# A change to a kernel

A Trainium2 kernel in raw Bass. Each change is traced through the code before it is run; then its result is given, and at the end why.

## The inputs

From the reference program:

~~~python
kernel_name = 'mk_conv_attn_hybrid_d2_conv_nhwc384_r4_0fae6f'
~~~

The reference program's inputs, by name, type and shape:

~~~text
x: float32 [8, 32, 32, 96]
L0_conv_qkv_w: float32 [96, 288]
L0_conv_qkv_b: float32 [288]
L0_conv_proj_w: float32 [96, 96]
L0_conv_proj_b: float32 [96]
L0_conv_rel_pos_h: float32 [63, 16]
L0_conv_rel_pos_w: float32 [63, 16]
L1_attn_w_attn: float32 [96, 288]
L1_attn_w_proj: float32 [96, 96]
L1_ffn_gate_w: float32 [96, 4]
L1_ffn_gate_b: float32 [4]
L1_ffn_w1: float32 [4, 96, 384]
L1_ffn_b1: float32 [4, 384]
L1_ffn_w2: float32 [4, 384, 96]
L1_ffn_b2: float32 [4, 96]
~~~

## The kernel

This version passes the check below. Parts that the changes do not touch are left out, as marked.

~~~python
from contextlib import ExitStack
import concourse.bass as bass
from concourse import mybir
F32 = mybir.dt.float32
F32R = mybir.dt.float32r
BF16 = mybir.dt.bfloat16
ALU = mybir.AluOpType
ACT = mybir.ActivationFunctionType
AX = mybir.AxisListType.X
B, HS, WS, C = 8, 32, 32, 96
T = HS * WS
NH, HD = 6, 16
P = 128
NT = T // P
HALF = 512
NC = T // HALF
PAIRS = NH // 2
NE, HID = 4, 384
HJ = HID // P
GROUP = C // 32
SCALE = HD ** -0.5
BIG = 1.0e30
WIN = 2 * HS - 1
GN_EPS, LN_EPS, GATE_EPS = 1e-5, 1e-5, 1e-9
REL_STEP = 4
REL_FILLS = HS // (2 * REL_STEP)
ATT_FILLS = NH * NT
Q_SLOTS = (0, 0, 1, 1, 0, 2)
K_SLOTS = (0, 1, 0, 1, 2, 0)
C_ID, C_GRP, C_TIE, C_S1, C_S2, C_END = 0, 128, 224, 240, 241, 242
STAGES = ("p_gn", "p_qkv0", "gn", "attn1", "p_rel", "lead", "turn", "attn0", "qkv0", "attn0b", "norm", "mix")
LEAD = 8
QKV_AT = 2 * NT + 2
def max_cols(layer, t, kc):
    return max(0, min(HALF, (t + 1) * P - kc * HALF)) if layer else HALF
def max_steps(layer, heads):
    return [(h, t, kc) for h in heads for t in range(NT) for kc in range(NC) if max_cols(layer, t, kc)]
MAX_STEPS = {"attn0": max_steps(0, range(2, NH)), "attn1": max_steps(1, range(2, NH)), "lead": max_steps(0, range(2))}
PER_PAIR = [len(MAX_STEPS[s]) // (PAIRS - 1) for s in ("attn0", "attn1")]
LEAD_EARLY = 8
MAXES = [("max", i) for i in range(2 * NT)]
MIX = ([("up", 0), ("up", 1), ("rel", 0), ("down", 0), ("val0", 0), ("up", 2), ("down", 1), ("val0", 1), ("ln", 0), ("den", 0),
        ("rel", 1), ("up", 3), ("down", 2), ("up", 4), ("res", 0), ("down", 3), ("nrm", 0), ("rel", 2), ("up", 5), ("down", 4),
        ("up", 6), ("tr", 0), ("down", 5), ("rel", 3), ("up", 7), ("qk", 0), ("qk", 1), ("val", 0), ("lev", 0), ("val", 1),
        ("down", 6), ("up", 8), ("gate", 0), ("down", 7), ("back", 0), ("up", 9), ("down", 8), ("back", 1)]
       + MAXES[:2] + [("up", 10)] + MAXES[2:4] + [("down", 9)] + MAXES[4:6] + [("up", 11), ("back", 2)] + MAXES[6:8]
       + [("down", 10)] + MAXES[8:10] + [("down", 11)] + MAXES[10:12] + [("back", 3)] + MAXES[12:])
def there(stage, kind):
    if stage in ("p_gn", "p_qkv0", "p_rel"):
        return kind == "first"
    if stage in ("gn", "qkv0", "rel"):
        return kind in ("first", "second", "body")
    if stage in ("attn1", "turn", "norm", "a"):
        return kind != "first"
    return kind != "last"
def parts(kind):
    return [p for p in ("rel", "a", "next_mix") if there(p, kind)]
def part_of(what):
    return "a" if what[0] in ("up", "down", "back", "gate") else "rel" if what[0] in ("rel", "val0") else "next_mix"
def steps(stage, kind):
    return [x for x in MIX if part_of(x) in parts(kind)]
def fills(stage, kind):
    return [x for x in steps(stage, kind) if x[0] in ("up", "max", "res", "tr", "qk", "val", "val0")]
def by_act(what):
    return what[0] in ("up", "tr", "val", "val0")
_ATT = {"attn0": 1, "attn1": 1}
_PROJ = {"norm": 1, "next_mix": 1}
_DEN = {"turn": 1, "next_mix": 1}
_GN = {"p_gn": 1, "gn": 1}
_QKV0 = {"p_qkv0": 1, "qkv0": 1}
_LEVELS = {"p_qkv0": 2, "qkv0": 2, "next_mix": 2}
_NORMS = {**_GN, **_PROJ}
INCS = {
# ... lines 74 to 105 left out
START = 2
def kind_of(it):
    if it is None:
        return "first"
    return "body" if not isinstance(it, int) else {0: "second", B - 2: "pre"}.get(it, "last")
def incs(sem, stage, kind):
    table = INCS[sem]
    if stage == "mix":
        return sum(table.get(p, 0) for p in parts(kind))
    return table.get(stage, 0) if there(stage, kind) else 0
def before(sem, stage, kind):
    return sum(incs(sem, s, kind) for s in STAGES[:STAGES.index(stage)])
def total(sem, kind):
    return before(sem, "mix", kind) + incs(sem, "mix", kind)
PER = {s: total(s, "body") for s in INCS}
def upto(sem, it, stage, n):
    kind = kind_of(it)
    here = START + before(sem, stage, kind) + n
    if it is None:
        return here
    here += total(sem, "first")
    if kind == "second":
        return here
    if kind == "last":
        return here + total(sem, "second") + (B - 3) * PER[sem] + total(sem, "pre")
    return it * PER[sem] + (total(sem, "second") - PER[sem] + here)
def att_t(layer, n):
    return ("attn0b", n - QKV_AT) if layer == 0 and n >= QKV_AT else (f"attn{layer}", n)
def att_m(layer, p):
    return ("attn1", p) if layer else ("attn0", p - 1) if p else ("lead", 0)
def next_layer0(it):
    return kind_of(it) in ("first", "second", "body")
def next_lead(it):
    return kind_of(it) != "last"
def t_slot(stage, n):
    return n % 2
def s_bank(stage, n):
    return n % 2
def q_from(layer, kt):
    return kt * P if layer else 0
def build(nc, x_tok, x_t, consts, hots, masks, w_qkv0, b_qkv0, w_p0, b_p0, rel_h, rel_w, w_qkv1, w_p1, gate_w, gate_b,
          w1, b1, w2, b2, out):
    with ExitStack() as ctx:
        def sb(name, shape, dt=F32):
            return ctx.enter_context(nc.sbuf_tensor(name, shape, dt))
        def ps(name, shape):
            return ctx.enter_context(nc.psum_tensor(name, shape, F32))
        sems = {n: ctx.enter_context(nc.semaphore(n)) for n in INCS}
# ... lines 154 to 178 left out
        rel_lead, rel_full, rel_free = sems["rel_lead"], sems["rel_full"], sems["rel_free"]
# ... lines 180 to 190 left out
        gate_max_ready = sems["gate_max_ready"]
# ... lines 192 to 195 left out
        m_free = sems["m_free"]
        y_free = sems["y_free"]
        const_in = ctx.enter_context(nc.semaphore("const_in"))
        setup = ctx.enter_context(nc.semaphore("setup"))
        first_x = ctx.enter_context(nc.semaphore("first_x"))
# ... lines 201 to 223 left out
        split = sb("split", [C, 2, 3, T], BF16)
# ... lines 225 to 227 left out
        qa = sb("qa", [P, NH, T], BF16)
        ka = sb("ka", [P, NH, T], BF16)
        qb = sb("qb", [C + 1, NH, T], F32R)
# ... lines 231 to 260 left out
        scr = nc.dram_tensor("scr", [C, 2, 3, T], BF16).ap()
        scr32 = nc.dram_tensor("scr32", [C, 4, T], F32).ap()
        scr_d = scr.rearrange("(h d) s l t -> d s l h t", d=HD)
        scr1 = nc.dram_tensor("scr1", [C, 2, 3, T], BF16).ap()
# ... lines 265 to 278 left out
        def _(sp):
# ... lines 280 to 283 left out
            def fill_slots(dst, src_d, s, slots, heads, done):
                for n, l in enumerate(slots):
                    sp.dma_start(dst[n * HD:(n + 1) * HD, heads, :], src_d[:, s, l, heads]).then_inc(done, 16)
            def gather(it, layer, p):
                sp.wait_ge(o_free, upto("o_free", it, f"attn{layer}", p + 1))
                for hh in range(2):
                    for c in range(NC):
                        h, j = 2 * p + hh, 32 * (2 * hh + c)
                        rows, cols = slice(h * HD, (h + 1) * HD), slice(c * HALF, (c + 1) * HALF)
                        sp.dma_start(au[rows, cols], ot[j:j + HD, p, :]).then_inc(au_in, 16)
                        sp.dma_start(lb[rows, cols], ot[j + HD:j + 2 * HD, p, :]).then_inc(au_in, 16)
            def spill_levels(it, st):
                sp.wait_ge(lvl3, upto("lvl3", it, st, 1))
                sp.dma_start(scr[:, 0], split[:, 0]).then_inc(spill_q, 16)
                sp.wait_ge(lvl3, upto("lvl3", it, st, 2))
                sp.dma_start(scr[:, 1], split[:, 1]).then_inc(spill_k, 16)
                sp.wait_ge(spill_q, upto("spill_q", it, st, 16))
                fill_slots(qr, scr_d, 0, Q_SLOTS, slice(0, NH), qr_in)
            def spill_wide(it, st):
                sp.wait_ge(wide3, upto("wide3", it, st, 1))
                sp.dma_start(scr32[:, 0:2], qb_raw[0:C, 0:2, :]).then_inc(spill_q, 16)
                sp.wait_ge(wide3, upto("wide3", it, st, 2))
                sp.dma_start(scr32[:, 2:4], qb_raw[0:C, 2:4, :]).then_inc(spill_k, 16)
                sp.wait_ge(spill_q, upto("spill_q", it, st, 32))
                sp.wait_ge(spill_k, upto("spill_k", it, st, 32))
            def operands0(heads):
                fill_slots(qa, scr_d, 0, Q_SLOTS[:4], heads, ab_in)
                fill_slots(ka, scr_d, 1, K_SLOTS[:4], heads, ab_in)
                for n in range(2):
                    rows = slice(64 + n * HD, 64 + (n + 1) * HD)
                    sp.dma_start(qb_raw[rows, heads, :], scr32_d[:, n, heads]).then_inc(ab_in, 16)
                    sp.dma_start(kb_raw[rows, heads, :], scr32_d[:, 3 - n, heads]).then_inc(ab_in, 16)
            def slots1(it):
                sp.wait_ge(lvl3, upto("lvl3", it, "mix", 1))
                sp.dma_start(scr1[:, 0], split[:, 0]).then_inc(spill_q, 16)
                sp.wait_ge(lvl3_k1, upto("lvl3_k1", it, "mix", 1))
                sp.dma_start(scr1[:, 1], split[:, 1]).then_inc(spill_k, 16)
                sp.wait_ge(spill_q, upto("spill_q", it, "mix", 16))
                fill_slots(qr, scr1_d, 0, Q_SLOTS, slice(0, 2), l1_first)
                sp.wait_ge(spill_k, upto("spill_k", it, "mix", 16))
                fill_slots(kr, scr1_d, 1, K_SLOTS, slice(0, 2), l1_first)
                fill_slots(qr, scr1_d, 0, Q_SLOTS, slice(2, NH), l1_in)
                fill_slots(kr, scr1_d, 1, K_SLOTS, slice(2, NH), l1_in)
            def load_x(row):
                sp.dma_start(xg[0:C, :], x_t[row]).then_inc(xt_in, 16)
            def attention1(it):
                if next_layer0(it):
                    load_x(it + 2)
                for p in range(PAIRS):
                    gather(it, 1, p)
            def attention0(it, row):
                sp.wait_ge(t_free, upto("t_free", it, "attn0", 0))
                sp.dma_start(x0[:, :, :], x_tok[row]).then_inc(x0_in, 16)
                gather(it, 0, 0)
                if next_layer0(it):
# ... lines 339 to 346 left out
                slots1(it)
            def store(it, row):
                sp.wait_ge(y_free, upto("y_free", it, "mix", NE))
                sp.dma_start(out[row], x2[:, :, :]).then_inc(out_done, 16)
            sp.wait_ge(setup, n_setup)
            sp.dma_start(xg[0:C, :], x_t[0]).then_inc(first_x, 16)
# ... lines 353 to 374 left out
        def _(pe):
            mm = nc.tensor.matmul
            def take_t(it, stage, n):
                pe.wait_ge(t_free, upto("t_free", it, stage, n - 1))
                return psT[:, t_slot(stage, n), :]
            def take_mixed(it, stage, what):
# ... lines 381 to 388 left out
                return psT[:, t_slot(stage, n), :]
            def qk(layer, o, s):
                k, w, x = C + 1 - layer, wqkv[layer], (xg, xnt)[layer]
                for c in range(NC):
                    last = mm(o[0:C, c * HALF:(c + 1) * HALF], w[0:k, s * C:(s + 1) * C],
                              x[0:k, c * HALF:(c + 1) * HALF], start=True, stop=True)
                last.then_inc(t_full, 1)
            def val(layer, o, half):
                k, w, x = C + 1 - layer, wqkv[layer], (xg, xnt)[layer]
                for i in range(4):
                    t = 4 * half + i
                    last = mm(o[:, i * C:(i + 1) * C], x[0:k, t * P:(t + 1) * P], w[0:k, 2 * C:3 * C],
                              start=True, stop=True)
                last.then_inc(t_full, 1)
            def bias(it, stage, g):
                pe.wait_ge(rel_free, upto("rel_free", it, stage, g))
                o = psOM[:, :, :].rearrange("p b f -> p (b f)")
                q_cols = qr[0:C, :, :].rearrange("c h (a b) -> c h a b", b=WS)
                for i in range(REL_STEP):
                    for u in range(2):
                        r = REL_STEP * (2 * g + u) + i
                        window = slice(HS - 1 - r, 2 * HS - 1 - r)
                        j = 2 * HS * u
                        mm(o[j:j + HS, 256 * i:256 * i + NH * WS], relt[:, 0, window], qr[0:C, :, r * WS:(r + 1) * WS],
                           start=True, stop=True)
                        last = mm(o[j + HS:j + 2 * HS, 256 * i:256 * i + NH * HS], relt[:, 1, window],
                                  q_cols[:, :, :, r], start=True, stop=True)
                last.then_inc(rel_full, 1)
# ... lines 417 to 438 left out
            def attention(it, layer):
# ... lines 440 to 484 left out
                for p in range(PAIRS):
# ... lines 486 to 492 left out
                    def between():
                        points[0] += 1
                        until = min(len(ahead), len(ahead) * points[0] // (5 * (NT - 2)))
                        for stage, fill in ahead[sent[0]:until]:
                            if stage == "lead" and fill == 0:
                                pe.wait_ge(ab_in, upto("ab_in", it, "lead", 0))
                            max_scores(it, stage, fill)
                        sent[0] = until
# ... lines 501 to 533 left out
            def tr_norm(it):
                pe.wait_ge(xn_tok_ready, upto("xn_tok_ready", it, "norm", 1))
                for b in range(NC):
                    pe.wait_ge(s_free, upto("s_free", it, "norm", b + 1))
                    for i in range(4):
                        last = mm(psS[0:C, b, i * P:(i + 1) * P], xn_tok[:, 4 * b + i, :], ident, is_transpose=True,
                                  start=True, stop=True)
                    last.then_inc(s_full, 1)
            def res(it, stage, layer):
                k = C + 1 - layer
                pe.wait_ge(att_ready, upto("att_ready", it, stage, 1))
                o = take_mixed(it, stage, ("res", layer))
                for t in range(NT):
                    a = (t // 4) * HALF + (t % 4) * C
                    last = mm(o[:, a:a + C], att[0:k, t * P:(t + 1) * P], wp[layer][0:k, :], start=True, stop=True)
                last.then_inc(t_full, 1)
            def tr(it, stage, layer):
                pe.wait_ge(xn_tok_ready, upto("xn_tok_ready", it, stage, 1))
                o = take_mixed(it, stage, ("tr", layer))
                for t in range(NT):
                    last = mm(o[0:C, t * P:(t + 1) * P], xn_tok[:, t, :], ident, is_transpose=True, start=True,
                              stop=True)
                last.then_inc(t_full, 1)
            def gate_scores(it):
                pe.wait_ge(s_free, upto("s_free", it, "mix", 0))
                pe.wait_ge(m_free, upto("m_free", it, "mix", 0))
                pe.wait_ge(rel_free, upto("rel_free", it, "mix", incs("rel_free", "mix", kind_of(it))))
                for t in range(NT):
                    last = mm(psM[:, t * NE:(t + 1) * NE], xf[:, t * P:(t + 1) * P], gw[:, :], start=True, stop=True)
                last.then_inc(m_full, 1)
            def up(it, stage, n):
                if n == 0:
                    pe.wait_ge(s_free, upto("s_free", it, stage, 0))
                o, (x, j) = take_mixed(it, stage, ("up", n)), divmod(n, HJ)
                a = x * HID + j * P
                for c in range(NC):
                    last = mm(o[:, c * HALF:(c + 1) * HALF], w1s[:, a:a + P], xf[:, c * HALF:(c + 1) * HALF],
                              start=True, stop=True)
                last.then_inc(t_full, 1)
            def down(it, stage, n):
                x, j = divmod(n, HJ)
                if j == 0:
# ... lines 576 to 586 left out
            def back(it, stage, x):
                i = x
                pe.wait_ge(s_free, upto("s_free", it, stage, 2 * i + 2))
                pe.wait_ge(y_free, upto("y_free", it, stage, i))
                if i == 0:
                    pe.wait_ge(m_free, upto("m_free", it, stage, 1))
                    pe.wait_ge(o_free, upto("o_free", it, stage, 0))
                for t in range(NT):
                    last = mm(psOM[:, t // 4, (t % 4) * C:(t % 4 + 1) * C], yts[x % 2][:, t * P:(t + 1) * P],
                              ident[0:C, 0:C], is_transpose=True, start=True, stop=True)
                last.then_inc(y_full, 1)
            def first_maxima(it, stage, i):
                o, (h, t) = take_mixed(it, stage, ("max", i)), divmod(i, NT)
                q, k, rows, layer = qr, kr, C, 1
# ... lines 601 to 611 left out
            def mix(it):
                for what, n in steps("mix", kind_of(it)):
                    if what == "gate":
                        gate_scores(it)
                    elif what == "val0":
                        val(0, take_mixed(it, "mix", (what, n)), n)
                    elif what == "rel":
                        if n == 0:
                            pe.wait_ge(qr_in, upto("qr_in", it, "mix", 0))
                            pe.wait_ge(o_free, upto("o_free", it, "mix", 0))
                            pe.wait_ge(m_free, upto("m_free", it, "mix", 0))
                        bias(it, "mix", n)
                    elif what == "up":
                        up(it, "mix", n)
                    elif what == "down":
                        down(it, "mix", n)
                    elif what == "back":
                        back(it, "mix", n)
                    elif what == "res":
                        res(it, "mix", n)
                    elif what == "tr":
                        tr(it, "mix", n)
                    elif what == "qk":
                        if n == 0:
                            fs = fills("mix", kind_of(it))
                            written = len([f for f in fs[:fs.index(("tr", 0)) + 1] if by_act(f)])
                            pe.wait_ge(ta_free, upto("ta_free", it, "mix", written))
                        qk(1, take_mixed(it, "mix", ("qk", n)), n)
                    elif what == "val":
                        val(1, take_mixed(it, "mix", ("val", n)), n)
                    elif what == "max":
                        if n == 0:
                            pe.wait_ge(l1_first, upto("l1_first", it, "mix", 192))
                        first_maxima(it, "mix", n)
            def group_means(it, st):
                pe.wait_ge(gstat, upto("gstat", it, st, 1))
                mm(psM[0:C, 256:258], group, gst[:, :], start=True, stop=True).then_inc(gsum_full, 1)
            def next_qkv(it, st):
                pe.wait_ge(xnt_gn, upto("xnt_gn", it, "gn" if st == "qkv0" else "p_gn", 1))
                for s in range(2):
                    qk(0, take_t(it, st, s), s)
                if st == "p_qkv0":
                    for b in range(2):
                        val(0, take_t(it, st, 2 + b), b)
                    pe.wait_ge(ta_free, upto("ta_free", it, st, 2))
            def prologue():
                group_means(None, "p_gn")
                next_qkv(None, "p_qkv0")
                pe.wait_ge(qr_in, upto("qr_in", None, "p_rel", 0))
                for g in range(REL_FILLS):
                    bias(None, "p_rel", g)
                group_means(None, "gn")
                pe.wait_ge(ab_in, upto("ab_in", None, "lead", 0))
                pe.wait_ge(rel_free, upto("rel_free", None, "lead", 0))
                for fill in range(len(MAX_STEPS["lead"])):
                    max_scores(None, "lead", fill)
                transpose_max(None, 0, 0)
# ... lines 669 to 686 left out
            mix(B - 1)
        def rel_views(dst, base, g, u):
            j = 2 * HS * u
            o = psOM[j:j + 2 * HS, :, :].rearrange("p b (i r) -> p (b i) r", r=256)[:, :, 0:NH * HS]
            r = slice(REL_STEP * (2 * g + u), REL_STEP * (2 * g + u + 1))
            return ((dst[base:base + HS].rearrange("p h (a b) -> p a h b", b=WS)[:, r],
                     o[0:HS].rearrange("p i (h b) -> p i h b", h=NH)),
                    (dst[base + HS:base + 2 * HS].rearrange("p h (a b) -> p h a b", b=WS)[:, :, :, r],
                     o[HS:2 * HS].rearrange("p i (h a) -> p h a i", h=NH)))
        @block.scalar
        def _(act):
            A = nc.scalar.activation
            def rstd_guess(it, stage, v, lnv, y):
                act.wait_ge(var_ready, upto("var_ready", it, stage, 1))
                A(lnv, v, ACT.Ln).then_inc(ln_var, 1)
                act.wait_ge(ln_var, upto("ln_var", it, stage, 1))
                A(y, lnv, ACT.Exp, scale=-0.5).then_inc(rs0, 1)
            def exp_table():
                nc.scalar.preload_act_table_set("natural_log_exp_and_others")
            def levels_a(it, stage, layer, s):
                n = s if layer == 0 else fills(stage, kind_of(it)).index(("qk", s))
                if s == 0:
                    act.wait_ge(spill_q, upto("spill_q", it, stage, 0))
                    act.wait_ge(spill_k, upto("spill_k", it, stage, 0))
                act.wait_ge(t_full, upto("t_full", it, stage, n + 1))
                A(split[:, s, 0, :], psT[0:C, t_slot(stage, n), :], ACT.Copy, scale=(1.0, SCALE)[s]).then_inc(lvl1, 1)
            def keep_values(it, stage, layer, b):
                n = 2 + b if stage == "p_qkv0" else fills(stage, kind_of(it)).index(("val" if layer else "val0", b))
                act.wait_ge(t_full, upto("t_full", it, stage, n + 1))
                A(vs[layer][:, 4 * b:4 * b + 4, :, 0:HD],
                  psT[:, t_slot(stage, n), 0:4 * C].rearrange("p (t h d) -> p t h d", t=4, h=NH),
                  ACT.Copy).then_inc(ta_free, 1)
            def levels_b(it, stage, layer, s):
                if stage == "qkv0":
                    act.wait_ge(r_free, upto("r_free", it, stage, s + 1))
                else:
                    freed = s + 1
                    if layer == 1:
                        fs = fills(stage, kind_of(it))
                        freed = len([f for f in fs[:fs.index(("qk", s)) + 1] if not by_act(f)])
                    act.wait_ge(t_free, upto("t_free", it, stage, freed))
                A(split[:, s, 1, :], res_of[s][0:C, :], ACT.Copy).then_inc(lvl2, 1)
            def levels_c(it, stage, s):
                act.wait_ge(lvl1, upto("lvl1", it, stage, s + 1))
                A(wide[:, 2 * s, :], split[:, s, 0, :], ACT.Copy)
                act.wait_ge(lvl3, upto("lvl3", it, stage, s + 1))
                A(wide[:, 2 * s + 1, :], split[:, s, 2, :], ACT.Copy).then_inc(wide3, 1)
            def neg_max(it, layer, p):
                ms, n = att_m(layer, p)
                act.wait_ge(m_full, upto("m_full", it, ms, n + 1))
                act.wait_ge(negmax_in, upto("negmax_in", it, ms, 16 * max(p - 1, 0) if layer else 0))
                A(negm[layer][:, p % 2, :], psM[0:2 * NT, 0:P], ACT.Copy, scale=-1.0).then_inc(m_free, 1)
                act.wait_ge(m_free, upto("m_free", it, ms, n + 1))
                row = (qb_raw, qr)[layer][C:C + 1, 2 * p:2 * p + 2, :]
                act.dma_start(row.rearrange("o h (t q) -> o (h t) q", q=P),
                              negm_raw[layer][:, p % 2, :]).then_inc(negmax_in, 16)
            def attention(it, layer):
                st = f"attn{layer}"
                def evacuate(p):
                    if layer == 0 and p == 0 and it is not None:
                        act.wait_ge(att_ready, upto("att_ready", it, "attn0", 0))
                    act.wait_ge(p_used, upto("p_used", it, st, 2 * NT * (p + 1)))
                    act.wait_ge(au_in, upto("au_in", it, st, 0))
                    A(ot[:, p, :], psO, ACT.Copy).then_inc(o_free, 1)
                if layer == 1:
                    neg_max(it, 1, 0)
                    exp_table()
                for p in range(PAIRS):
                    next_q = layer == 0 and next_layer0(it)
                    for kt in range(NT):
                        for hh in range(2):
                            n = (p * NT + kt) * 2 + hh
                            ts, m = att_t(layer, n)
                            act.wait_ge(t_full, upto("t_full", it, ts, m + 1))
                            act.wait_ge(p_used, upto("p_used", it, st, max(n - 3, 0)))
                            q0 = q_from(layer, kt)
                            A(probs[:, n % 4, q0:T], psT[:, t_slot(ts, m), q0:T], ACT.Exp).then_inc(t_free, 1)
                        if kt == 0 and p >= 1:
                            evacuate(p - 1)
                        if next_q and p == 1 and kt == 0:
                            for s in range(2):
                                levels_a(it, "qkv0", 0, s)
                        if kt == NT - 2 and p + 1 < PAIRS:
                            neg_max(it, layer, p + 1)
                        elif kt == NT - 2 and layer == 1 and next_lead(it):
                            neg_max(it, 0, 0)
                        if kt == 2 and p == 1 and layer == 1 and next_layer0(it):
                            rstd_guess(it, "gn", gm[:, 3:4], gm[:, 4:5], gm[:, 5:6])
                        if kt == 2 and p == 0 and layer == 0 and it is not None:
                            den(it, "turn")
                        if layer == 0 and p == PAIRS - 1 and it is not None and kt == 2:
                            rstd_guess(it, "norm", sm[:, 5, :], sm[:, 6, :], sm[:, 7, :])
                        if next_q and p == 1 and kt in (1, 2):
                            levels_b(it, "qkv0", 0, kt - 1)
                        if next_q and p == 1 and kt == 4:
                            levels_c(it, "qkv0", 0)
                        if next_q and p == 2 and kt == 1:
                            levels_c(it, "qkv0", 1)
                evacuate(PAIRS - 1)
            def den(it, stage):
                act.wait_ge(au_in, upto("au_in", it, stage, 0))
                act.wait_ge(lvl3, upto("lvl3", it, stage, 0))
                A(il[:, :], lb[:, :], ACT.Ln).then_inc(lnl, 1)
                act.wait_ge(lnl, upto("lnl", it, stage, 1))
                A(il[:, :], il[:, :], ACT.Exp, scale=-1.0).then_inc(il0, 1)
            def rel(it, stage, g):
                if g == 0:
                    act.wait_ge(spill_q, upto("spill_q", it, stage, 0))
                    act.wait_ge(spill_k, upto("spill_k", it, stage, 0))
                act.wait_ge(rel_full, upto("rel_full", it, stage, g + 1))
                for u in range(2):
                    rows, cols = rel_views(qa, 64, g, u)
                    A(rows[0], rows[1], ACT.Copy).then_inc(rel_lead, 1)
                    A(cols[0], cols[1], ACT.Copy).then_inc(rel_lead, 1)
            def tr(it, stage, layer):
                n = fills(stage, kind_of(it)).index(("tr", layer))
                act.wait_ge(t_full, upto("t_full", it, stage, n + 1))
                A(xnt[0:C, :], psT[0:C, t_slot(stage, n), :], ACT.Copy).then_inc(ta_free, 1)
            def gelu(it, stage, n):
                fill = fills(stage, kind_of(it)).index(("up", n))
                used = n - 4
                done = used // HJ
                if done >= 0 and used % HJ == HJ - 1:
                    act.wait_ge(s_full, upto("s_full", it, stage, 2 * (done + 1)))
                elif done >= 0:
                    act.wait_ge(h_used, upto("h_used", it, stage, (HJ - 1) * done + used % HJ + 1))
                act.wait_ge(t_full, upto("t_full", it, stage, fill + 1))
                A(hbuf[:, n % 4, :], psT[:, t_slot(stage, fill), :], ACT.Gelu).then_inc(ta_free, 1)
            def expert_out(it, stage, x):
                i = x
                act.wait_ge(y_full, upto("y_full", it, stage, max(i - 1, 0)))
                for c in range(NC):
                    act.wait_ge(s_full, upto("s_full", it, stage, 2 * i + c + 1))
                    A(yts[x % 2][:, c * HALF:(c + 1) * HALF], psS[0:C, c, :], ACT.Identity,
                      bias=b2s[:, x:x + 1]).then_inc(s_free, 1)
            def mix(it):
                for what, n in steps("mix", kind_of(it)):
                    if what == "gate":
                        act.wait_ge(gate_max_ready, upto("gate_max_ready", it, "mix", 1))
                        A(g4[:, 1], g4[:, 0], ACT.Exp).then_inc(gate_exp_ready, 1)
                    elif what == "val0":
                        keep_values(it, "mix", 0, n)
                    elif what == "rel":
                        rel(it, "mix", n)
                    elif what == "up":
                        gelu(it, "mix", n)
                    elif what == "down" and n % HJ == HJ - 1:
                        expert_out(it, "mix", n // HJ)
                    elif what == "ln":
                        exp_table()
                        den(it, "mix")
                    elif what == "nrm":
                        exp_table()
                        rstd_guess(it, "mix", sm[:, 5, :], sm[:, 6, :], sm[:, 7, :])
                    elif what == "tr":
                        tr(it, "mix", n)
                    elif what == "qk":
                        levels_a(it, "mix", 1, n)
                    elif what == "val":
                        keep_values(it, "mix", 1, n)
                    elif what == "lev":
                        for s in range(2):
                            levels_b(it, "mix", 1, s)
# ... lines 850 to 855 left out
            for b in range(2):
                keep_values(None, "p_qkv0", 0, b)
            for s in range(2):
                levels_b(None, "p_qkv0", 0, s)
            for s in range(2):
                levels_c(None, "p_qkv0", s)
            for g in range(REL_FILLS):
                rel(None, "p_rel", g)
            rstd_guess(None, "gn", gm[:, 3:4], gm[:, 4:5], gm[:, 5:6])
            neg_max(None, 0, 0)
            attention(None, 0)
            mix(None)
            attention(0, 1)
            attention(0, 0)
# ... lines 870 to 882 left out
        def _(pool):
            def level3(it, stage):
                for s in range(1 if stage == "mix" else 2):
                    pool.wait_ge(lvl2, upto("lvl2", it, stage, s + 1))
                    nc.gpsimd.tensor_tensor(split[:, s, 2, :], res_of[s][0:C, :], split[:, s, 1, :],
                                            ALU.subtract).then_inc(lvl3, 1)
            def den(it):
                g = nc.gpsimd
                pool.wait_ge(il0, upto("il0", it, "turn", 1))
# ... lines 892 to 895 left out
                pool.wait_ge(pool_chain, upto("pool_chain", it, "turn", 3))
                g.tensor_tensor(il[:, :], att[0:C, :], lb[:, :], ALU.subtract).then_inc(pool_chain, 1)
                pool.wait_ge(pool_chain, upto("pool_chain", it, "turn", 4))
                g.tensor_tensor(att[0:C, :], il[:, :], au[:, :], ALU.mult).then_inc(att_ready, 1)
# ... lines 900 to 913 left out
        def _(dve):
            V = nc.vector
            done = [0]
            def ready(ins):
                done[0] += 1
                ins.then_inc(setup, 1)
                dve.wait_ge(setup, done[0])
            dve.wait_ge(const_in, 16 * len(loads))
# ... lines 922 to 944 left out
            def link(it, stage, ins):
                key = (kind_of(it), stage)
                count[key] = count.get(key, 0) + 1
                ins.then_inc(dve_chain, 1)
                dve.wait_ge(dve_chain, upto("dve_chain", it, stage, count[key]))
            def newton(it, stage, v, y, tmp, out):
                dve.wait_ge(rs0, upto("rs0", it, stage, 1))
                link(it, stage, V.tensor_tensor(tmp, y, y, ALU.mult))
                link(it, stage, V.tensor_tensor(tmp, tmp, v, ALU.mult))
                link(it, stage, V.tensor_scalar(tmp, tmp, -0.5, 1.5, ALU.mult, ALU.add))
                link(it, stage, V.tensor_tensor(out, y, tmp, ALU.mult))
            def group_stats(it, st):
                if st == "p_gn":
                    dve.wait_ge(first_x, 16)
                else:
                    dve.wait_ge(xt_in, upto("xt_in", it, st, 16))
                for c in range(NC):
                    ins = V.bn_stats(gs6[:, c, :], xg[0:C, c * HALF:(c + 1) * HALF])
                link(it, st, ins)
                means = gs6[:, :, :].rearrange("p c (k s) -> p (c k) s", s=3)[:, :, 1]
                sqs = gs6[:, :, :].rearrange("p c (k s) -> p (c k) s", s=3)[:, :, 2]
                link(it, st, V.tensor_tensor(gsm[:, 0:4], means, means, ALU.mult))
                V.reduce_sum(gst[:, 0:1], means, AX)
                V.reduce_sum(gsm[:, 4:5], gsm[:, 0:4], AX)
                link(it, st, V.reduce_sum(gsm[:, 5:6], sqs, AX))
                V.scalar_tensor_tensor(out=gst[:, 1:2], in0=gsm[:, 5:6], scalar=4.0 / T, in1=gsm[:, 4:5],
                                       op0=ALU.mult, op1=ALU.add).then_inc(gstat, 1)
            def group_var(it, st):
                dve.wait_ge(gsum_full, upto("gsum_full", it, st, 1))
                V.tensor_scalar(gm[:, 0:2], psM[0:C, 256:258], 0.25, None, ALU.mult).then_inc(gsum_free, 1)
                dve.wait_ge(gsum_free, upto("gsum_free", it, st, 1))
                link(it, st, V.scalar_tensor_tensor(out=gm[:, 2:3], in0=gm[:, 0:1], scalar=gm[:, 0:1], in1=gm[:, 1:2],
                                                op0=ALU.mult, op1=ALU.subtract))
                V.tensor_scalar(gm[:, 3:4], gm[:, 2:3], -1.0, GN_EPS, ALU.mult, ALU.add).then_inc(var_ready, 1)
            def group_norm(it, st):
                newton(it, st, gm[:, 3:4], gm[:, 5:6], gm[:, 6:7], gm[:, 7:8])
                V.tensor_scalar(xg[0:C, :], xg[0:C, :], gm[:, 0:1], gm[:, 7:8], ALU.subtract,
                                ALU.mult).then_inc(xnt_gn, 1)
            def residual(it, stage, layer, s):
                n = s if layer == 0 else fills(stage, kind_of(it)).index(("qk", s))
                dve.wait_ge(lvl1, upto("lvl1", it, stage, s + 1))
                if layer == 0 and s == 1:
                    dve.wait_ge(att_ready, upto("att_ready", it, stage, 0))
                V.scalar_tensor_tensor(out=res_of[s][0:C, :], in0=psT[0:C, t_slot(stage, n), :],
                                       scalar=(1.0, SCALE)[s], in1=split[:, s, 0, :], op0=ALU.mult,
                                       op1=ALU.subtract).then_inc(r_free if stage == "qkv0" else t_free, 1)
            def maxima(it, st, fills):
                layer = 1 if st == "attn1" else 0
                for fill in fills:
# ... lines 994 to 998 left out
                    if (fill + 1) % PER_PAIR[layer] == 0:
                        dve.wait_ge(s_free, upto("s_free", it, st, fill + 1))
                        dve.wait_ge(m_full, upto("m_full", it, st, max(p - 1, 0)))
                        V.tensor_tensor(mrow[:, p % 2, :], mx[layer][:, p % 2, :, 0], mx[layer][:, p % 2, :, 1],
                                        ALU.max).then_inc(rowmax, 1)
            def den(it, st):
                dve.wait_ge(il0, upto("il0", it, st, 1))
                link(it, st, V.tensor_tensor(lb[:, :], lb[:, :], il[:, :], ALU.mult))
                link(it, st, V.scalar_tensor_tensor(out=il[:, :], in0=lb[:, :], scalar=2.0, in1=il[:, :],
                                                op0=ALU.subtract, op1=ALU.mult))
                V.scalar_tensor_tensor(out=att[0:C, :], in0=il[:, :], scalar=-1.0, in1=au[:, :], op0=ALU.mult,
                                       op1=ALU.mult).then_inc(att_ready, 1)
            def res(it, st, layer):
                old, new = ((x0, x1), (x1, x2))[layer]
                new_b, old_b = (x[:, :, :].rearrange("p (b t) c -> p b (t c)", b=NC) for x in (new, old))
# ... lines 1014 to 1039 left out
                V.tensor_scalar(sm[:, 5, :], sm[:, 4, :], LN_EPS, None, ALU.add).then_inc(var_ready, 1)
            def nrm(it, st, layer):
                new = (x1, x2)[layer]
                newton(it, st, sm[:, 5, :], sm[:, 7, :], sm[:, 9, :], sm[:, 10, :])
                for t in range(NT):
                    ins = V.tensor_scalar(xn_tok[:, t, :], new[:, t, :], sm[:, 8, t:t + 1], sm[:, 10, t:t + 1],
                                          ALU.subtract, ALU.mult)
                ins.then_inc(xn_tok_ready, 1)
            def gates(it):
                st = "mix"
                dve.wait_ge(m_full, upto("m_full", it, st, 1))
                s = psM[:, 0:NT * NE].rearrange("p (t x) -> p t x", x=NE)
                def over(row):
                    return row.unsqueeze(2).to_broadcast([P, NT, NE])
                link(it, st, V.reduce_max(gden[:, 0, :], s, AX))
                V.tensor_tensor(g4[:, 0], s, over(gden[:, 0, :]), ALU.subtract).then_inc(gate_max_ready, 1)
                dve.wait_ge(gate_exp_ready, upto("gate_exp_ready", it, st, 1))
                link(it, st, V.reduce_sum(gden[:, 1, :], g4[:, 1], AX))
                link(it, st, V.reciprocal(gden[:, 2, :], gden[:, 1, :]))
                link(it, st, V.tensor_tensor(g4[:, 2], g4[:, 1], over(gden[:, 2, :]), ALU.mult))
                shape = [P, NT, NE, NE]
                mine = g4[:, 2].unsqueeze(3).to_broadcast(shape)
                other = g4[:, 2].unsqueeze(2).to_broadcast(shape)
                V.tensor_tensor(g16[:, 0], other, mine, ALU.is_gt)
                link(it, st, V.tensor_tensor(g16[:, 1], other, mine, ALU.is_equal))
                tie = cst[:, C_TIE:C_TIE + NE * NE].rearrange("p (i j) -> p i j", j=NE).unsqueeze(1).to_broadcast(shape)
                link(it, st, V.tensor_tensor(g16[:, 1], g16[:, 1], tie, ALU.mult))
                link(it, st, V.tensor_tensor(g16[:, 0], g16[:, 0], g16[:, 1], ALU.add))
                link(it, st, V.reduce_sum(g4[:, 3], g16[:, 0], AX))
                link(it, st, V.scalar_tensor_tensor(out=g4[:, 4], in0=g4[:, 3], scalar=1.5, in1=g4[:, 2],
                                                op0=ALU.is_lt, op1=ALU.mult))
                link(it, st, V.reduce_sum(gden[:, 0, :], g4[:, 4], AX))
                link(it, st, V.tensor_scalar(gden[:, 1, :], gden[:, 0, :], GATE_EPS, None, ALU.add))
                link(it, st, V.reciprocal(gden[:, 2, :], gden[:, 1, :]))
                V.tensor_tensor(g4[:, 0], g4[:, 4], over(gden[:, 2, :]), ALU.mult).then_inc(m_free, 1)
            def first_maxima(it, st, n):
                fill = fills(st, kind_of(it)).index(("max", n))
                cols = (n % NT + 1) * P
                if n == 0:
                    dve.wait_ge(m_full, upto("m_full", it, st, 0))
                dve.wait_ge(t_full, upto("t_full", it, st, fill + 1))
                V.reduce_max(mrow[:, 0, n:n + 1], psT[:, t_slot(st, fill), 0:cols], AX).then_inc(t_free, 1)
            def expert_add(it, stage, x):
                i = x
                dve.wait_ge(y_full, upto("y_full", it, stage, i + 1))
                dve.wait_ge(y_free, upto("y_free", it, stage, i))
                for t in range(NT):
                    y = psOM[:, t // 4, (t % 4) * C:(t % 4 + 1) * C]
                    ins = V.scalar_tensor_tensor(out=x2[:, t, :], in0=y, scalar=g4[:, 0, t, x:x + 1],
                                                 in1=x2[:, t, :], op0=ALU.mult, op1=ALU.add)
                ins.then_inc(y_free, 1)
            def norm(it):
                res(it, "norm", 1)
                nrm(it, "norm", 1)
                for b in range(NC):
                    dve.wait_ge(s_full, upto("s_full", it, "norm", 2 + b + 1))
                    V.tensor_copy(xf[0:C, b * HALF:(b + 1) * HALF], psS[0:C, b, :]).then_inc(s_free, 1)
            def rel(it, stage, g):
                for u in range(2):
                    views = zip(rel_views(qa, 64, g, u), rel_views(qb, 0, g, u))
                    for i, (lead, rest) in enumerate(views):
                        dve.wait_ge(rel_lead, upto("rel_lead", it, stage, 4 * g + 2 * u + i + 1))
                        ins = V.tensor_tensor(rest[0], rest[1], lead[0], ALU.subtract)
                ins.then_inc(rel_free, 1)
            def mix(it):
                st = "mix"
                for what, n in steps(st, kind_of(it)):
                    if what == "gate":
                        gates(it)
                        dve.wait_ge(m_free, upto("m_free", it, st, 1))
                    elif what == "rel":
                        rel(it, st, n)
                    elif what == "back":
                        expert_add(it, st, n)
                    elif what == "den":
                        den(it, st)
                    elif what == "res":
                        res(it, st, n)
                    elif what == "nrm":
                        nrm(it, st, n)
                    elif what == "qk":
                        residual(it, st, 1, n)
                    elif what == "lev":
                        dve.wait_ge(lvl2, upto("lvl2", it, st, 2))
                        V.tensor_tensor(split[:, 1, 2, :], res_of[1][0:C, :], split[:, 1, 1, :],
                                        ALU.subtract).then_inc(lvl3_k1, 1)
                    elif what == "max":
                        first_maxima(it, st, n)
# ... lines 1128 to 1150 left out
                    maxima(it, "attn0", range(2 * per))
            group_stats(None, "p_gn")
            group_var(None, "p_gn")
            group_norm(None, "p_gn")
            for s in range(2):
                residual(None, "p_qkv0", 0, s)
            for g in range(REL_FILLS):
                rel(None, "p_rel", g)
            group_stats(None, "gn")
            group_var(None, "gn")
            group_norm(None, "gn")
            maxima(None, "lead", range(len(MAX_STEPS["lead"])))
            attention0(None)
            mix(None)
# ... lines 1165 to 1194 left out
def _hots(np):
    key = np.arange(T)
    return np.concatenate([key[None, :] // WS == np.arange(HS)[:, None],
                           key[None, :] % WS == np.arange(WS)[:, None]]).astype(np.float32)
def _masks(np):
    i, j = np.arange(P)[:, None], np.arange(P)[None, :]
    return np.concatenate([np.where(j > i, -BIG, 0), np.where(i > j, -BIG, 0)], 1).astype(np.float32)
def kernel(x, L0_conv_qkv_w, L0_conv_qkv_b, L0_conv_proj_w, L0_conv_proj_b, L0_conv_rel_pos_h, L0_conv_rel_pos_w,
# ... lines 1203 to 1206 left out
    def table(r):
        return np.tile(np.asarray(r)[::-1].T, (len(K_SLOTS), 1))
# ... lines 1209 to 1223 left out
    args = [nc.dram_tensor(n, a.shape, mybir.dt.from_np(a.dtype), kind="ExternalInput").ap()
            for n, a in arrays.items()]
    out = nc.dram_tensor("out", (B, P, NT, C), F32, kind="ExternalOutput").ap()
# ... lines 1227 to 1231 left out
~~~

## The check

Each version is built for the chip and then run in the instruction-level simulator with its race detector on. The run must end, and the outputs must be finite and agree with the reference within bounds. A version can fail by a data race, a semaphore race, a deadlock, NaN or inf, wrong values, a read of memory that it has not written, or a refusal by the build. The simulator fills memory that was never written with NaN and refuses most reads of bytes that still belong to an earlier tile.

## Change 1, to the kernel above

~~~diff
--- before.py
+++ after.py
@@ -39,12 +39,13 @@
 PER_PAIR = [len(MAX_STEPS[s]) // (PAIRS - 1) for s in ("attn0", "attn1")]
 LEAD_EARLY = 8
 MAXES = [("max", i) for i in range(2 * NT)]
-MIX = ([("up", 0), ("up", 1), ("rel", 0), ("down", 0), ("val0", 0), ("up", 2), ("down", 1), ("val0", 1), ("ln", 0), ("den", 0),
-        ("rel", 1), ("up", 3), ("down", 2), ("up", 4), ("res", 0), ("down", 3), ("nrm", 0), ("rel", 2), ("up", 5), ("down", 4),
-        ("up", 6), ("tr", 0), ("down", 5), ("rel", 3), ("up", 7), ("qk", 0), ("qk", 1), ("val", 0), ("lev", 0), ("val", 1),
-        ("down", 6), ("up", 8), ("gate", 0), ("down", 7), ("back", 0), ("up", 9), ("down", 8), ("back", 1)]
-       + MAXES[:2] + [("up", 10)] + MAXES[2:4] + [("down", 9)] + MAXES[4:6] + [("up", 11), ("back", 2)] + MAXES[6:8]
-       + [("down", 10)] + MAXES[8:10] + [("down", 11)] + MAXES[10:12] + [("back", 3)] + MAXES[12:])
+def seq(text):
+    names = {"u": "up", "d": "down", "b": "back", "m": "max", "R": "rel", "H": "rhi", "L": "rlo", "v": "val0", "V": "val", "q": "qk"}
+    return [(names.get(w.rstrip("0123456789"), w.rstrip("0123456789")), int(w.lstrip("abcdefghijklmnopqrstuvwxyzRHLV") or 0))
+            for w in text.split()]
+MIX = seq("gate u0 u1 R0 d0 H0 L0 H1 L1 v0 u2 d1 v1 ln den R1 u3 H2 L2 d2 H3 u4 res d3 nrm L3 u5 d4 tr u6 R2 d5 q0 H4 L4 H5 q1 L5 V0 lev V1 R3 "
+          "H6 L6 H7 L7 u7 d6 gates u8 d7 b0 u9 d8 b1 u10 d9 u11 b2 "
+          "m0 m1 m2 d10 m3 m4 m5 d11 m6 m7 m8 b3 m9 m10 m11 m12 m13 m14 m15")
 def there(stage, kind):
     if stage in ("p_gn", "p_qkv0", "p_rel"):
         return kind == "first"
@@ -56,7 +57,7 @@
 def parts(kind):
     return [p for p in ("rel", "a", "next_mix") if there(p, kind)]
 def part_of(what):
-    return "a" if what[0] in ("up", "down", "back", "gate") else "rel" if what[0] in ("rel", "val0") else "next_mix"
+    return "a" if what[0] in ("up", "down", "back", "gate", "gates") else "rel" if what[0] in ("rel", "rhi", "rlo", "val0") else "next_mix"
 def steps(stage, kind):
     return [x for x in MIX if part_of(x) in parts(kind)]
 def fills(stage, kind):
@@ -319,6 +320,7 @@
                 sp.wait_ge(lvl3_k1, upto("lvl3_k1", it, "mix", 1))
                 sp.dma_start(scr1[:, 1], split[:, 1]).then_inc(spill_k, 16)
                 sp.wait_ge(spill_q, upto("spill_q", it, "mix", 16))
+                sp.wait_ge(rel_full, upto("rel_full", it, "mix", incs("rel_full", "mix", kind_of(it))))
                 fill_slots(qr, scr1_d, 0, Q_SLOTS, slice(0, 2), l1_first)
                 sp.wait_ge(spill_k, upto("spill_k", it, "mix", 16))
                 fill_slots(kr, scr1_d, 1, K_SLOTS, slice(0, 2), l1_first)
@@ -557,7 +559,6 @@
             def gate_scores(it):
                 pe.wait_ge(s_free, upto("s_free", it, "mix", 0))
                 pe.wait_ge(m_free, upto("m_free", it, "mix", 0))
-                pe.wait_ge(rel_free, upto("rel_free", it, "mix", incs("rel_free", "mix", kind_of(it))))
                 for t in range(NT):
                     last = mm(psM[:, t * NE:(t + 1) * NE], xf[:, t * P:(t + 1) * P], gw[:, :], start=True, stop=True)
                 last.then_inc(m_full, 1)
@@ -591,6 +592,7 @@
                 if i == 0:
                     pe.wait_ge(m_free, upto("m_free", it, stage, 1))
                     pe.wait_ge(o_free, upto("o_free", it, stage, 0))
+                    pe.wait_ge(rel_free, upto("rel_free", it, stage, incs("rel_free", stage, kind_of(it))))
                 for t in range(NT):
                     last = mm(psOM[:, t // 4, (t % 4) * C:(t % 4 + 1) * C], yts[x % 2][:, t * P:(t + 1) * P],
                               ident[0:C, 0:C], is_transpose=True, start=True, stop=True)
@@ -619,7 +621,7 @@
                         if n == 0:
                             pe.wait_ge(qr_in, upto("qr_in", it, "mix", 0))
                             pe.wait_ge(o_free, upto("o_free", it, "mix", 0))
-                            pe.wait_ge(m_free, upto("m_free", it, "mix", 0))
+                            pe.wait_ge(gate_max_ready, upto("gate_max_ready", it, "mix", incs("gate_max_ready", "mix", kind_of(it))))
                         bias(it, "mix", n)
                     elif what == "up":
                         up(it, "mix", n)
@@ -789,15 +791,15 @@
                 A(il[:, :], lb[:, :], ACT.Ln).then_inc(lnl, 1)
                 act.wait_ge(lnl, upto("lnl", it, stage, 1))
                 A(il[:, :], il[:, :], ACT.Exp, scale=-1.0).then_inc(il0, 1)
-            def rel(it, stage, g):
-                if g == 0:
+            def rel_high(it, stage, k):
+                g, u = divmod(k, 2)
+                if k == 0:
                     act.wait_ge(spill_q, upto("spill_q", it, stage, 0))
                     act.wait_ge(spill_k, upto("spill_k", it, stage, 0))
                 act.wait_ge(rel_full, upto("rel_full", it, stage, g + 1))
-                for u in range(2):
-                    rows, cols = rel_views(qa, 64, g, u)
-                    A(rows[0], rows[1], ACT.Copy).then_inc(rel_lead, 1)
-                    A(cols[0], cols[1], ACT.Copy).then_inc(rel_lead, 1)
+                rows, cols = rel_views(qa, 64, g, u)
+                A(rows[0], rows[1], ACT.Copy).then_inc(rel_lead, 1)
+                A(cols[0], cols[1], ACT.Copy).then_inc(rel_lead, 1)
             def tr(it, stage, layer):
                 n = fills(stage, kind_of(it)).index(("tr", layer))
                 act.wait_ge(t_full, upto("t_full", it, stage, n + 1))
@@ -826,8 +828,8 @@
                         A(g4[:, 1], g4[:, 0], ACT.Exp).then_inc(gate_exp_ready, 1)
                     elif what == "val0":
                         keep_values(it, "mix", 0, n)
-                    elif what == "rel":
-                        rel(it, "mix", n)
+                    elif what == "rhi":
+                        rel_high(it, "mix", n)
                     elif what == "up":
                         gelu(it, "mix", n)
                     elif what == "down" and n % HJ == HJ - 1:
@@ -859,8 +861,8 @@
                 levels_b(None, "p_qkv0", 0, s)
             for s in range(2):
                 levels_c(None, "p_qkv0", s)
-            for g in range(REL_FILLS):
-                rel(None, "p_rel", g)
+            for k in range(2 * REL_FILLS):
+                rel_high(None, "p_rel", k)
             rstd_guess(None, "gn", gm[:, 3:4], gm[:, 4:5], gm[:, 5:6])
             neg_max(None, 0, 0)
             attention(None, 0)
@@ -1045,7 +1047,7 @@
                     ins = V.tensor_scalar(xn_tok[:, t, :], new[:, t, :], sm[:, 8, t:t + 1], sm[:, 10, t:t + 1],
                                           ALU.subtract, ALU.mult)
                 ins.then_inc(xn_tok_ready, 1)
-            def gates(it):
+            def gate_max(it):
                 st = "mix"
                 dve.wait_ge(m_full, upto("m_full", it, st, 1))
                 s = psM[:, 0:NT * NE].rearrange("p (t x) -> p t x", x=NE)
@@ -1053,6 +1055,10 @@
                     return row.unsqueeze(2).to_broadcast([P, NT, NE])
                 link(it, st, V.reduce_max(gden[:, 0, :], s, AX))
                 V.tensor_tensor(g4[:, 0], s, over(gden[:, 0, :]), ALU.subtract).then_inc(gate_max_ready, 1)
+            def gates(it):
+                st = "mix"
+                def over(row):
+                    return row.unsqueeze(2).to_broadcast([P, NT, NE])
                 dve.wait_ge(gate_exp_ready, upto("gate_exp_ready", it, st, 1))
                 link(it, st, V.reduce_sum(gden[:, 1, :], g4[:, 1], AX))
                 link(it, st, V.reciprocal(gden[:, 2, :], gden[:, 1, :]))
@@ -1094,21 +1100,24 @@
                 for b in range(NC):
                     dve.wait_ge(s_full, upto("s_full", it, "norm", 2 + b + 1))
                     V.tensor_copy(xf[0:C, b * HALF:(b + 1) * HALF], psS[0:C, b, :]).then_inc(s_free, 1)
-            def rel(it, stage, g):
-                for u in range(2):
-                    views = zip(rel_views(qa, 64, g, u), rel_views(qb, 0, g, u))
-                    for i, (lead, rest) in enumerate(views):
-                        dve.wait_ge(rel_lead, upto("rel_lead", it, stage, 4 * g + 2 * u + i + 1))
-                        ins = V.tensor_tensor(rest[0], rest[1], lead[0], ALU.subtract)
-                ins.then_inc(rel_free, 1)
+            def rel_low(it, stage, k):
+                g, u = divmod(k, 2)
+                views = zip(rel_views(qa, 64, g, u), rel_views(qb, 0, g, u))
+                for i, (lead, rest) in enumerate(views):
+                    dve.wait_ge(rel_lead, upto("rel_lead", it, stage, 2 * k + i + 1))
+                    ins = V.tensor_tensor(rest[0], rest[1], lead[0], ALU.subtract)
+                if u == 1:
+                    ins.then_inc(rel_free, 1)
             def mix(it):
                 st = "mix"
                 for what, n in steps(st, kind_of(it)):
                     if what == "gate":
+                        gate_max(it)
+                    elif what == "gates":
                         gates(it)
                         dve.wait_ge(m_free, upto("m_free", it, st, 1))
-                    elif what == "rel":
-                        rel(it, st, n)
+                    elif what == "rlo":
+                        rel_low(it, st, n)
                     elif what == "back":
                         expert_add(it, st, n)
                     elif what == "den":
@@ -1154,8 +1163,8 @@
             group_norm(None, "p_gn")
             for s in range(2):
                 residual(None, "p_qkv0", 0, s)
-            for g in range(REL_FILLS):
-                rel(None, "p_rel", g)
+            for k in range(2 * REL_FILLS):
+                rel_low(None, "p_rel", k)
             group_stats(None, "gn")
             group_var(None, "gn")
             group_norm(None, "gn")
~~~

### Trace

1. Hunks in order.
 - `MIX` is rebuilt by `seq`; `rel` splits into R (PE), H (ACT) and L (DVE), and gate splits into `gate` and `gates`.
 - `part_of` learns the new names.
 - `slots1` gains a `rel_full` wait before writing `qr`.
 - `gate_scores` loses its `rel_free` wait (`psM`).
 - `back` 0 gains a wait on all `rel_free`.
 - R0 swaps its `m_free` wait for `gate_max_ready`.
 - ACT `rel` becomes `rel_high(k)`, with `g, u = divmod(k, 2)` (`psOM`, `qa`, `rel_lead`); the prologue loops k over 8.
 - DVE `gates` splits into `gate_max` and `gates` (`gden`, `g4`).
 - DVE `rel` becomes `rel_low(k)` (`qb`, `rel_free`); its prologue also loops over 8.

2. Parser. "u0" gives name "u" and int("0"). "m15" gives ("max", 15). "gate", "gates", "ln", "den", "res", "nrm", "tr" and "lev" strip to an empty string, so the index is 0. "R3", "H7", "L7" and "V1" lose their capital, which is in the `lstrip` set. The list holds u0-11, d0-11, b0-3, R0-3, H0-7, L0-7, v0-1, V0-1, q0-1 and m0-15, each once. The number of fills is unchanged, so slot parity at the end of the mix holds.

3. Counts. ACT increments `rel_lead` twice per k, 16 over 8 k, as before. DVE waits `2 * k + i + 1`: k=0 gives 1, 2; k=3 gives 7, 8; k=7 gives 15, 16. The old form was 4g+2u+i+1, which is equal. `rel_free` rises only at u=1, four times. `gate_max` has one `link` and `gates` has the rest, so the `dve_chain` total is unchanged.

4. Does R0 overwrite `psM` while the gate scores are read? `bias` writes columns 256i of both `psOM` banks. The allocation is left out; `back` waiting for both `m_free` and `o_free` fits `psO` and `psM` being its two banks. DVE reads the scores in `reduce_max` (linked) and in the subtract, which carries `.then_inc(gate_max_ready, 1)`. R0 waits for exactly that count, and later `gates` does not read `psM`. Ordered.

5. What did the removed `m_free` wait in R0 cover? It covered ACT's `neg_max` reads of `psM`. In kinds with "a", `gate_scores` precedes R0 on PE and still waits `m_free`. In kind "first" there is no gate and the `gate_max_ready` target is only the starting value. There `o_free` decides: ACT's last `evacuate` follows every `neg_max` of the layer, each followed by `act.wait_ge(m_free, ...)` on itself. R0's `o_free` wait at mix 0 therefore carries it.

6. `gate_scores` is now at the head, without `rel_free`. Its own mix's bias fills come later on PE, guarded by step 4. Earlier fills of `psM` are closed by `m_free`, and `xf` by `s_free` at mix 0, whose last increments are norm's `tensor_copy`. The last `evacuate` may still be reading `psO`. `psO` fills a 512-column `ot` row and accumulates while maxima are transposed into `psM`, so it is the other bank.

7. `back` 0 writes both banks. It needs L7 finished: `rel_free` at `incs(...)`=4 in second and body, 0 in pre and last. L7 precedes b0 in the list. The `m_free` 1 increment comes from `gates`, also before b0.

8. `qr` hazard. R3 now follows q0, q1 and lev, so layer 1's fill of `qr` could overtake it. The new SP wait requires all four `rel_full` before `fill_slots(qr, scr1_d, ...)`, and the heads 2 to 5 fill comes later on SP. `kr` is not read by bias. `split` and `scr1` are not read by bias either. That closes the overwrite.

9. Does the added SP wait deadlock? R3 needs `rel_free` 3, that is L5, H5 and R2. All stand earlier in each engine's list, and none needs an SP transfer after `slots1` begins. m0's `l1_first` 192 (12 DMAs) comes after R3 on PE. No cycle.

10. R to H to L order. R1 needs L1, R2 needs L3, R3 needs L5; each L stands before its R. H2 needs R1, H4 needs R2, H6 needs R3; all hold. Could ACT H1 meet DVE L0 in one bank and quadrant? u=0 uses partitions 0-63 and u=1 uses 64-127. Within one k, rows and cols use different 32-partition quadrants, and DVE waits per view. By the Trainium skill's PSUM page, different quadrants of one bank may be accessed together. H2 against L1 is separated by R1's `rel_free` wait.

11. Expert chain. gelu u4 needs d0; u6 needs d2's `s_full`, and d2 is earlier; u7 needs d3; u8 needs d4; u9 needs d5; u10 needs d6; u11 needs d7. All are earlier. `expert_out` at d8 waits `y_full` 1 (b0 earlier), and at d11 waits 2 (b1 earlier). b2 needs `s_free` 6, given at d8. b3 needs 8, given at d11.

12. Fill chain: ...u4 res u5 tr u6 q0 q1 V0 V1 u7. Each fill's consumer is at its own item, so reuse two fills later depends on an earlier item. `levels_b` counts non-ACT fills up to qk. PE's `xnt` wait counts ACT fills through tr. Both are computed from the list. `take_mixed` is partly left out, so its exact wait is not visible.

13. Norm chain. `den` is after `ln`, `res` after `den`, and `nrm` after `res`. L3 follows `nrm` on DVE, and its H3 is earlier on ACT. `residual` writes `res_of`, whose aliases are left out. It already runs beside layer 0 attention's reads of `qa` and `qb` in stage qkv0, and nothing printed ties it to the heads L4-L7 write.

14. `g4[:, 0]`: `gate_max` writes, ACT Exp reads, and `gates` rewrites only after `gate_exp_ready`. Its neighbours use `sm`, not `gden`. `expert_add` reads `g4[:, 0]` later on DVE with b0, behind `dve.wait_ge(m_free, ...)`. `over` is redefined in `gates`, so no name is missing.

15. Semaphore races. The next `gate_max_ready` increment needs the next `m_full` from PE, which has passed its wait. The next `rel_full` needs the next `qr_in` from SP, which has passed its own. Both waits are single-meaning.

16. Weighing. Every moved access has a closing wait. The riskiest is layer 1's `qr` fill against R3, closed by the new `rel_full` wait, followed by R0 over the gate scores, closed by `gate_max_ready`. Residual doubt lies in the omitted `take_mixed` and aliases. The forecast is a pass.

Verdict before the run: it passes the check (chance of passing: 86 in 100).

### Result

The version passed the check. It also gave the right result on a Trainium2 chip.

## Why change 1 passed

A near version deadlocked:

~~~text
DeadlockException: Deadlock detected!
simulate(): machine quiescent with 66 timeline(s) still parked — deadlock:
  core 0 I-1503: parked on SemWait { wait: SyncWait { sync_type: semaphore, id: 127, ant_name: Some("rel_free"), wait_mode: sem_ge_imm, wait_value: Some(9), wait_reg: None }, receive_overhead_ns: 29 }
  core 0 I-1520: parked on Device
~~~

From that version to this one:

~~~diff
--- before.py
+++ after.py
@@ -44,6 +44,6 @@
     return [(names.get(w.rstrip("0123456789"), w.rstrip("0123456789")), int(w.lstrip("abcdefghijklmnopqrstuvwxyzRHLV") or 0))
             for w in text.split()]
-MIX = seq("gate u0 u1 R0 d0 H0 L0 H1 L1 v0 u2 d1 v1 ln den R1 u3 H2 L2 d2 H3 u4 res d3 nrm L3 u5 d4 tr u6 R2 d5 q0 H4 q1 R3 "
-          "V0 L4 H5 lev L5 V1 H6 L6 H7 L7 u7 d6 gates u8 d7 b0 u9 d8 b1 u10 d9 u11 b2 "
+MIX = seq("gate u0 u1 R0 d0 H0 L0 H1 L1 v0 u2 d1 v1 ln den R1 u3 H2 L2 d2 H3 u4 res d3 nrm L3 u5 d4 tr u6 R2 d5 q0 H4 L4 H5 q1 L5 V0 lev V1 R3 "
+          "H6 L6 H7 L7 u7 d6 gates u8 d7 b0 u9 d8 b1 u10 d9 u11 b2 "
           "m0 m1 m2 d10 m3 m4 m5 d11 m6 m7 m8 b3 m9 m10 m11 m12 m13 m14 m15")
 def there(stage, kind):
~~~

PE, ACT and DVE each walk the same `MIX` in list order, taking their own items, so `R3` must not precede on PE anything that ACT needs before `H5`.

`bias` waits `pe.wait_ge(rel_free, upto("rel_free", it, stage, g))`. For `R3` in the first mix that is START 2 + 4 from `p_rel` + 3 = 9, the `rel_free` value in the near version's message. The third increment of the mix comes from `L5`, which needs `H5`'s `rel_lead`.

The near version had `q1 R3 V0 L4 H5`. PE stopped at `R3` before `V0`. ACT reached `V0` before `H5`, and `keep_values` waited for that value fill's `t_full`. So `R3` needs `L5`, `L5` needs `H5`, `H5` stands behind ACT's `V0`, and `V0` stands behind `R3` on PE. The only semaphore wait in the printed message is the `rel_free` one; the rest of the cycle is read from the printed `MIX`, `keep_values` and `rel_low`.

In this version `R2 d5 q0 H4 L4 H5 q1 L5 V0 lev V1 R3` puts both `H5` and `L5` ahead of `V0` and `R3`. The deciding rule is in the code: program order per engine plus these waits.

Moving `R3` behind the projections exposes `qr` to layer 1's fill, and the new `rel_full` wait in `slots1` orders that. A version without that wait was not run.

The trace in hindsight. The forecast was right. Step 9 decided it: `R3` needs `rel_free` 3, that is `L5`, `H5` and `R2`, all earlier in each engine's list. Step 10 gives the same chain, and step 8 closes the `qr` overwrite.



Neither step 9 nor step 10 asks what stands in front of `H5` on ACT. The item that made the near version's cycle was `V0`.

Steps 4 and 6 inferred the `psO` and `psM` banks, step 12 left `take_mixed` unseen, and step 13 guessed at the aliases of `res_of`. The pass shows no conflict in the simulated run at those places; it does not print the omitted lines.

To carry over. When one shared list drives several in-order engines and its items are moved, follow each wait to its producer and check that everything queued ahead of that producer can finish without the waiting engine's later items.
